# A change to a kernel

A Trainium2 kernel in raw Bass. Each change is traced through the code before it is run; then its result is given, and at the end why.

## The inputs

From the reference program:

~~~python
kernel_name = 'mk_gps_d1_gnn_r8_34b063'
~~~

The reference program's inputs, by name, type and shape:

~~~text
x: float32 [6250, 256]
src: int32 [206250]
dst: int32 [206250]
L0_gnn_W: float32 [256, 256]
L0_gnn_b: float32 [256]
L0_mix_w_qkv: float32 [1536, 256]
L0_mix_w_out: float32 [256, 512]
L0_mix_b_out: float32 [256]
L0_ffn_gate_w: float32 [256, 8]
L0_ffn_gate_b: float32 [8]
L0_ffn_w1: float32 [8, 256, 1024]
L0_ffn_b1: float32 [8, 1024]
L0_ffn_w2: float32 [8, 1024, 256]
L0_ffn_b2: float32 [8, 256]
~~~

## The kernel

This version passes the check below. Parts that the changes do not touch are left out, as marked.

~~~python
import concourse.bass as bass
import numpy as np
from concourse import mybir
from collections import namedtuple
from contextlib import ExitStack
F32 = mybir.dt.float32
F32R = mybir.dt.float32r
F16 = mybir.dt.float16
BF16 = mybir.dt.bfloat16
I32 = mybir.dt.int32
ALU = mybir.AluOpType
ACT = mybir.ActivationFunctionType
AX = mybir.AxisListType
P = 128
N = 6250
D = 256
DC = D // P
E = 206250
NB = -(-N // P)
NPAD = NB * P
# ... lines 21 to 37 left out
SLOT = 64
TILES = P // 2
CHUNK = 16
CG = CHUNK // 4
CHUNKS = TILES // CHUNK
GROUP = 4
SLOTS = TILES // GROUP
# ... lines 45 to 50 left out
NE = 8
# ... lines 52 to 60 left out
NQ = NB // 2
EPS = 1e-5
KV_C = 22
H_LATE = {KV_C: (21, 22, 23, *range(24, 35)), KV_C + 1: (*range(35, 40), *range(9)), NQ: (9, 10, 11, *range(40, NB))}
H_POOL = range(12, 21)
N_LATE = sum(len(t) for t in H_LATE.values())
H_TILES = 3
N_TILES = N_LATE - len(H_LATE[NQ]) + H_TILES
HPLACES = (0, 2)
# ... lines 70 to 73 left out
EB = 7
# ... lines 75 to 82 left out
DG = D + NE
GROUPS = ((0, CT // 2), (CT // 2, CT // 4), (CT // 2 + CT // 4, CT - CT // 2 - CT // 4))
UPS = len(GROUPS) * FC
Y_STEPS = 2
NY = 4
# ... lines 88 to 94 stand in the diff
        return ctx.enter_context(nc.sbuf_tensor(name, shape, dt))
    def sem(name):
        return ctx.enter_context(nc.semaphore(name))
    def dram(name, shape, dt=F32):
        return nc.dram_tensor(name, shape, dt, kind="Internal").ap()
    src_pad = dram("src_pad", (E + SLOT,), I32)
# ... lines 101 to 106 stand in the diff
    reg_a = room(early, "reg_a", [P, NB * D])
    reg_c = room(early, "reg_c", [P, 8832])
    reg_e = room(early, "reg_e", [P, 4448])
# ... lines 110 to 116 left out
    reg_b = sb("reg_b", [P, NB * D])
    reg_d = sb("reg_d", [P, 3328])
    xn_all = reg_a[:, 0:NB * D].rearrange("p (t d) -> p t d", t=NB)
    ATN = NB * P // 2
    AT = [reg_a[:, k * ATN:(k + 1) * ATN].bitcast(F16).rearrange("p (h d) -> p h d", h=NB) for k in range(2)]
    HIN, LON = CHUNK * 2 * NB // 2, CHUNK * P // 2
    o = 2 * ATN
# ... lines 124 to 132 stand in the diff
    gx = [reg_b[:, 2 * WN + k * GXN:2 * WN + (k + 1) * GXN].rearrange("p (c d) -> p c d", c=CT) for k in range(2)]
# ... lines 134 to 152 left out
    for _ in range(HBUF):
# ... lines 154 to 182 left out
    slot_src = reg_d[:, 0:NB * SLOT].bitcast(I32).rearrange("p (b j) -> p b j", b=NB)
# ... lines 184 to 190 left out
    v_sb = reg_e[:, 3104:4128].rearrange("p (m d) -> p m d", m=2)
# ... lines 192 to 197 stand in the diff
    mix_inv = reg_e[:, 2560:2560 + DG]
# ... lines 199 to 203 left out
    iota_k = sb("iota_k", [P, SLOT])
    ident = sb("ident", [P, P])
# ... lines 206 to 220 left out
    row_f, row_i = sb("row_f", [P, NB]), sb("row_i", [P, NB], I32)
# ... lines 222 to 227 stand in the diff
    x_idx = sb("x_idx", [P, 1], I32)
# ... lines 229 to 232 left out
    deg_rs = sb("deg_rs", [P, NB])
# ... lines 234 to 236 left out
    norm_bc, gnn_b_bc = sb("norm_bc", [P, D]), sb("gnn_b_bc", [P, D])
    mix_bc, b_out_bc = sb("mix_bc", [P, DG]), sb("b_out_bc", [P, D])
    gate_w_sb = sb("gate_w_sb", [P, DC, NE])
    gate_b_bc = sb("gate_b_bc", [P, NE])
# ... lines 241 to 263 left out
        for _ in range(n - 1):
# ... lines 265 to 275 left out
    bank = [ctx.enter_context(nc.psum_tensor(f"bank{k}", [P, 512], F32)) for k in range(8)]
# ... lines 277 to 286 left out
    agg_ps = bank[0:2]
    tile_ps = [bank[k] for k in (2, 5, 6, 3)]
# ... lines 289 to 294 left out
    total_ps = bank[2][:, 3 * NE:4 * NE]
# ... lines 296 to 302 stand in the diff
    edge_set, end_ready, degin_set, degT_ready, more_set, more_out = (
        sem(n) for n in ("edge_set", "end_ready", "degin_set", "degT_ready", "more_set", "more_out"))
    slots_in, key_int = sem("slots_in"), sem("key_int")
# ... lines 306 to 309 left out
    deg_set = sem("deg_set")
# ... lines 311 to 329 stand in the diff
    unit_set, unit_hi, unit_lo = sem("unit_set"), sem("unit_hi"), sem("unit_lo")
# ... lines 331 to 335 left out
    fin_mix, fin_relu, fin_ss, fin_nr, fin_var, fin_sd2, fin_xn2, fin_xn2T, fin_xn2T_out, fin_xn2_hi, fin_xn2_lo = (
        sem(n) for n in ("fin_mix", "fin_relu", "fin_ss", "fin_nr", "fin_var", "fin_sd2", "fin_xn2",
                         "fin_xn2T", "fin_xn2T_out", "fin_xn2_hi", "fin_xn2_lo"))
    fin_gate, tok_st, out_st = sem("fin_gate"), sem("tok_st"), sem("out_st")
    route_d, route_exp, route_hot, route_cum, slot_hot, slot_used, inv_added = (
        sem(n) for n in ("route_d", "route_exp", "route_hot", "route_cum", "slot_hot", "slot_used", "inv_added"))
# ... lines 342 to 348 left out
        sem(n) for n in ("xT_ready", "xT_hi_set", "xT_lo_set", "up_ready", "hid_full_set", "hid_hi_set", "hid_lo_set"))
    down_ready, y_read, y_scaled, y_dve, y_fixed, y_ready = (
        sem(n) for n in ("down_ready", "y_read", "y_scaled", "y_dve", "y_fixed", "y_ready"))
# ... lines 352 to 366 left out
        first = next(places)
        for _ in range(n - 1):
# ... lines 369 to 374 left out
    last_fin = Finish(
        one(D), halves(place_of(D)), one(D), one(D), one(D), one(TOKW), halves(reg_c[:, 0:D]),
        halves(reg_c[:, D:2 * D]), [place_of(D)], *(place_of(1) for _ in range(6)), [place_of(6)], one(2),
        bank[3][:, 0:D].rearrange("p (m d) -> p m d", m=1), halves(bank[5][:, 0:D]))
    rooms = iter(range(2 * D, LON))
    def of_three(n):
        at = [next(rooms) for _ in range(3 * n)]
# ... lines 382 to 391 left out
    def fin_of(q):
# ... lines 393 to 399 stand in the diff
        def pairs(with_rounds):
            if ahead:
                ahead()
                blocks(with_rounds)
            def pair(q):
                gnn(q * 2 + 3, 1, lambda place: first(q, place), with_rounds)
                gnn(q * 2 + 4, 0, lambda place: second(q, place), with_rounds)
            pair(0)
            with eng.Fori(1, NQ - 2) as q:
                pair(q)
            pair(NQ - 2)
        if not ahead:
            blocks(True)
        all_rounds = eng.value_load(more_at[0:1, NB:NB + 1], min_val=0, max_val=XMAX)
# ... lines 414 to 420 stand in the diff
        pair(0)
        with eng.Fori(0, KV_C // 2 - 1) as i:
            pair(i * 2 + 1, 1)
            pair(i * 2 + 2, 0)
# ... lines 425 to 430 stand in the diff
        return isinstance(b, int) and b == n
    def blocks_of(q):
        return 1 if isinstance(q, int) and q == NQ else 2
    def head_cols(h):
        return slice(h * INNER, (h + 1) * INNER)
    def apart(eng):
        eng.sem_inc(passed, 1)
# ... lines 438 to 445 left out
    def sum_part(s):
        return range((s - 1) * NB // (SLOTS - 1), s * NB // (SLOTS - 1)) if s else range(0)
    def last_block(b):
        return fixed(b, NB - 1)
    def h_tiles(q, half):
        first = sum(len(t) for p, t in H_LATE.items() if p < q)
# ... lines 452 to 463 left out
    def if_filled(eng, count, g, work, signals, also=None):
# ... lines 465 to 476 left out
        t0, n = GROUPS[g]
# ... lines 478 to 485 left out
    def _(sp):
# ... lines 487 to 507 left out
        sp.dma_start(wq[:, :, :], wv[:, 0:IC, :]).then_inc(w_in2, 16)
# ... lines 509 to 517 stand in the diff
                n = LAST if rows is x_bias or rows is out else P
            rows = rows[ds(first, n), :]
# ... lines 520 to 584 left out
    def _(pool):
# ... lines 586 to 601 left out
        for half in range(2):
            at = slice(half * DH, (half + 1) * DH)
            g.memset(center[at, at], -1.0 / DH).then_inc(pool_c, 1)
        pool.wait_ge(pool_c, 9)
# ... lines 606 to 616 stand in the diff
        mark(utri[:, :], ALU.is_gt, 0, 1.0, [[-1, P]], 1).then_inc(consts, 1)
        mark(valid[:, :], ALU.is_gt, LAST, 0.0, [[0, 1]], -1).then_inc(consts, 1)
        mark(next_row[:, :], ALU.not_equal, -1, 1.0, [[-1, P]], 1).then_inc(consts, 1)
# ... lines 620 to 640 left out
        def chain(ins):
            n_edge[0] += 1
            ins.then_inc(edge_pool, 1)
            pool.wait_ge(edge_pool, n_edge[0])
# ... lines 645 to 684 left out
        def more(b, rounds):
            def work(r):
# ... lines 687 to 699 left out
                g.indirect_dma_start(out=x_src[:, :], out_offset=None, in_=src_table,
                                     in_offset=bass.IndirectOffsetOnAxis(ap=x_idx[:, 0:1], axis=0)
                                     ).then_inc(x_in_s, 16)
            more_rounds(pool, rounds, work)
        def h_part(tiles):
# ... lines 705 to 712 stand in the diff
        g.dma_start(x_bias[:, :], b_out.rearrange("(a d) -> a d", a=1).to_broadcast([N, D]), accum_op=ALU.add
# ... lines 714 to 719 left out
        def gnn(b, k, fin, with_rounds=True):
            if with_rounds and not fixed(b, 0):
# ... lines 722 to 728 stand in the diff
        pool.wait_ge(out_st, 16 * (NQ + 2))
# ... lines 730 to 733 left out
        def take(k, c, sem_in):
            nc.gpsimd.indirect_dma_start(out=gx[k][:, c, :], out_offset=None, in_=tok_rows[:, :],
                                         in_offset=bass.IndirectOffsetOnAxis(ap=take_idx[k][:, c:c + 1], axis=0),
# ... lines 737 to 803 left out
    def _(act):
# ... lines 805 to 890 left out
        def kv_pair(q, k, rows=0):
# ... lines 892 to 915 left out
        def roots():
            act.wait_ge(deg_set, 1)
            a.activation(deg_sd[:, :], deg[:, :], ACT.Sqrt, scale=HSCALE ** 2).then_inc(deg_rt, 1)
            act.wait_ge(degin_set, 2)
            a.activation(in_sd[:, :], rin[:, :], ACT.Sqrt, scale=HSCALE ** 2).then_inc(deg_rt, 1)
# ... lines 921 to 927 stand in the diff
# ... lines 928 to 989 left out
        def gnn(b, k, fin, with_rounds=True):
            if fixed(b, 1):
                act.wait_ge(h_pool, len(H_POOL))
                act.wait_ge(more_out, 1)
                act.wait_ge(deg_ok, 2)
            for s in range(SLOTS):
                act.wait_ge(tile_ready, b * SLOTS + s + 1)
                apart(act)
                tile_evac(k, s, s % len(tile_ps)).then_inc(tile_out, 1)
                if s == 2 and not last_block(b):
                    key_evac(b + 1, 1 - k)
                if fin:
                    fin(s)
            if not fixed(b, 0):
                more(b - 1, 1 - k, rounds_of(act, b - 1) if with_rounds else None)
        def prepare(b, s):
            if (b, s) == (0, 9):
                act.wait_ge(mix_prep, MIX["r_ready"])
                for m in range(2):
                    ins = a.activation(r_sb[:, 2 * m:2 * m + 2, :].rearrange("p c d -> p (c d)"), r_ps[m][:, :],
                                       ACT.Copy, scale=1.0 / N)
# ... lines 1011 to 1017 stand in the diff
                act.wait_ge(mix_prep, MIX["mix_max"])
                a.activation(mix_bc[:, :], mix_bc[:, :], ACT.Sqrt).then_inc(mix_prep, 1)
# ... lines 1020 to 1030 stand in the diff
                    ins = a.activation(o.junk[m], o.relu[:, m, :], ACT.Square, accum_out=o.ss[:, m:m + 1])
                ins.then_inc(fin_ss, 1)
            if s == 11:
                act.wait_ge(fin_ss, q + 1)
                a.activation(o.nr[:, 0:w], o.ss[:, 0:w], ACT.Sqrt).then_inc(fin_nr, 1)
        def second(q, s):
            w, o = blocks_of(q), fin_of(q)
            if s == 3:
                act.wait_ge(fin_var, q + 1)
                a.activation(o.sd2[:, 0:w], o.mv[:, 0:w, 1], ACT.Sqrt, bias=eps[:, :]).then_inc(fin_sd2, 1)
            if s == 4:
                act.wait_ge(fin_xn2, q + 1)
                a.activation(o.xn2_hl[:, 0, 0:w, :], o.tok[:, 0:w, 0:D], ACT.Copy, scale=HSCALE).then_inc(fin_xn2_hi, 1)
            if s == 11:
                act.wait_ge(fin_xn2T, q + 1)
                a.activation(o.xn2T[:, :, 0:w, :], o.tp_ps[:, :, 0:w, :], ACT.Copy).then_inc(fin_xn2T_out, 1)
            if s == 15:
                exps(q)
# ... lines 1049 to 1054 left out
        def tail():
# ... lines 1056 to 1065 left out
            for s in (3, 4, 11):
# ... lines 1067 to 1073 stand in the diff
        def high_rows(e, ps):
# ... lines 1075 to 1124 left out
    def _(pe):
        t_ = nc.tensor
# ... lines 1127 to 1167 left out
        def early_steps():
# ... lines 1169 to 1175 stand in the diff
            pe.wait_ge(head_set, 1)
# ... lines 1177 to 1212 left out
        def thirds(out_ps, m, right, left=xnT_t):
# ... lines 1214 to 1281 left out
        def block_keys(b, k):
            pe.wait_ge(key_set, b + 1)
            keys_T(key_t[k][:, 0, :], key_t[k][:, 1, :]).then_inc(key_ready, 1)
        def late_pair(q, k):
            def beside(n):
# ... lines 1287 to 1294 left out
                if (q, n) == (NQ - 1, 0):
                    block_keys(0, 0)
                    pe.wait_ge(more_set, 1)
# ... lines 1298 to 1304 stand in the diff
            if (b, s) == (0, 5):
# ... lines 1306 to 1322 left out
        def build(c, s, bk):
            for i in range(GROUP):
                ins = t_.matmul(tile_ps[bk][:, i * 2 * NB:(i + 1) * 2 * NB], lo_ring[c][:, s % CG * GROUP + i, :],
                                hi_ring[c][:, s % CG * GROUP + i, :], start=True, stop=True)
            return ins
# ... lines 1328 to 1334 stand in the diff
            def work(r):
                pe.wait_ge(x_key, r + 1)
# ... lines 1337 to 1347 left out
                pe.wait_ge(x_tile_out, r * SLOTS + SLOTS)
                apart(pe)
# ... lines 1350 to 1379 stand in the diff
            w, o = blocks_of(q), fin_of(q)
            if s == 5 and not first_pair(q):
                pe.wait_ge(key_out, min(q * 2 + 5, NB) if isinstance(q, int) else q * 2 + 5)
                pe.wait_ge(inv_added, q)
                count(q - 1)
            if s == 6:
                if fixed(q, 0):
                    pe.wait_ge(mix_prep, MIX["mix_set"])
                pe.wait_ge(xT_ld, (q + 1) * 16)
                for m in range(w):
                    ins = thirds(o.mix_ps[:, m, :], m, lambda l, c: mix_hl[:, l, c, 0:D], o.xnT)
                ins.then_inc(fin_mix, 1)
            if s == 14 and not first_pair(q):
                place(q - 1)
# ... lines 1394 to 1416 left out
        def count(q, w=2, o=pair_route):
            pe.wait_ge(route_hot, q + 1)
            for m in range(w):
                t_.matmul(o.cum_ps[:, m, :], utri16[:, :], o.hot[:, m, :], start=True, stop=False)
                for j in range(m):
                    t_.matmul(o.cum_ps[:, m, :], ones16[:, :], o.hot[:, j, :], start=False, stop=False)
                ins = t_.matmul(o.cum_ps[:, m, :], ones16[:, :], routed[:, :], start=False, stop=True)
            ins.then_inc(route_cum, 1)
        def place(q, w=2, o=pair_route):
            pe.wait_ge(slot_hot, q + 1)
            for m in range(w):
                ins = t_.matmul(inv_ps, o.low_hot[:, m, :], o.high_val[:, m, :], start=(m == 0), stop=(m == w - 1))
            ins.then_inc(slot_used, 1)
# ... lines 1430 to 1460 left out
            busy(30)
# ... lines 1462 to 1468 stand in the diff
                    pe.wait_ge(gx_first[p], 32)
# ... lines 1470 to 1524 left out
    def _(dve):
        v_ = nc.vector
        n_pre = [0]
        def link(ins):
            n_pre[0] += 1
            ins.then_inc(dve_pre, 1)
            dve.wait_ge(dve_pre, n_pre[0])
# ... lines 1532 to 1635 left out
        def hist_pair(q, _=0):
# ... lines 1637 to 1650 left out
        def block_ends():
            dve.wait_ge(end_ready, 1)
            v_.tensor_tensor(deg_in[:, :], end_ps, edge_0[:, 0:NB], ALU.subtract).then_inc(degin_set, 1)
# ... lines 1654 to 1672 stand in the diff
            if k == 0:
# ... lines 1674 to 1699 left out
        def late_pair(q, _):
# ... lines 1701 to 1718 left out
            if q == NQ:
                h_low(q, 0)
                mix_input()
                chunk(0, 2, 2).then_inc(tiles_set, 1)
                h_low(q, 1)
# ... lines 1724 to 1741 stand in the diff
                dve.wait_ge(x_in_s, r * 16 + 16)
                left = deg_k[:, ds(b, 1)]
# ... lines 1744 to 1756 left out
                for c in range(CHUNKS):
                    if c:
                        dve.wait_ge(x_tile, r * SLOTS + c * CG)
                    g0 = c * CHUNK
# ... lines 1761 to 1767 stand in the diff
                        dve.wait_ge(tile_ready, b * SLOTS)
                    chunk(k, CHUNKS - 1, RING - 1).then_inc(tiles_set, 1)
                elif not fixed(b, NB - 1):
                    if c == 1:
                        dve.wait_ge(key_out, b + 2)
                    dve.wait_ge(tile_ready, b * SLOTS + c * CG)
# ... lines 1774 to 1792 stand in the diff
# ... lines 1793 to 1800 left out
        def prepare(b, c):
# ... lines 1802 to 1815 left out
            if (b, c) == (2, 3):
# ... lines 1817 to 1828 stand in the diff
                else:
# ... lines 1830 to 1836 stand in the diff
# ... lines 1837 to 1853 left out
        def mix_rows(q):
            w, o = blocks_of(q), fin_of(q)
            dve.wait_ge(fin_mix, q + 1)
            step(v_.tensor_tensor(o.mixed[:, 0:w, :], o.mix_ps[:, 0:w, :],
# ... lines 1858 to 1867 stand in the diff
                dve.wait_ge(fin_sd2, q + 1)
                step(v_.reciprocal(o.rstd[:, 0:w], o.sd2[:, 0:w]), q)
                for m in range(w):
# ... lines 1871 to 1876 stand in the diff
                                        ALU.mult, ALU.subtract).then_inc(fin_xn2_lo, 1)
# ... lines 1878 to 1897 left out
        def add_slots(p):
            dve.wait_ge(inv_added, p + 1)
            dve.wait_ge(slot_used, p + 2)
            v_.tensor_tensor(inv_acc[:, :], inv_acc[:, :], inv_ps, ALU.add).then_inc(inv_added, 1)
        def route(p, q, w=2, o=pair_route):
# ... lines 1903 to 1929 left out
        def tail():
# ... lines 1931 to 1944 left out
# ... lines 1945 to 1951 stand in the diff
            n_inv[0] += 1
            ins.then_inc(inv_dve, 1)
            dve.wait_ge(inv_dve, n_inv[0])
# ... lines 1955 to 2052 left out
~~~

## The check

Each version is built for the chip and then run in the instruction-level simulator with its race detector on. The run must end, and the outputs must be finite and agree with the reference within bounds. A version can fail by a data race, a semaphore race, a deadlock, NaN or inf, wrong values, a read of memory that it has not written, or a refusal by the build. The simulator fills memory that was never written with NaN and refuses most reads of bytes that still belong to an earlier tile. The race detector takes semaphore waits and drains, with what follows from them, as order. Queue order serves between TensorE's matmuls and transposes, except in the row-tile case below; on another engine it does not order a compute instruction's write after an earlier compute instruction's read, whatever the distance. It also counts as data races, when nothing orders them, two engines on one PSUM bank and 32-partition quadrant, reads included; two matmuls from different row tiles of one tiling mode into one bank and quadrant; and two Pool instructions in which different Q7 cores both read or both write the same 16 partitions, the cores being counted from each operand's start partition. A wait on an engine's compute instruction covers its earlier compute instructions. Most reads of SBUF or PSUM bytes last written under another tensor's name are refused, padding included.

## Change 1, to the kernel above

~~~diff
--- before.py
+++ after.py
@@ -88,7 +88,25 @@
 NH = 4
 XB = 6
 XB_ROWS = 250
+GATHERED = (7, 15)
+GB = 2 * len(GATHERED)
+GROUNDS = 56
+GACC = 2
+GSPACE = 28
+HG = 7
+H_GROUPS = (3, 4, 0, 2, 5, 6, 1)
+DENSE = [b for b in range(NB) if b // 2 not in GATHERED]
+AT_POS = {b: p for p, b in enumerate(DENSE)}
+assert NB % HG == 0 and HG * D <= 2048 and GROUNDS % GACC == 0 and GROUNDS <= SLOT
 ROWS_LATE = {1: 2, 2: 3}
+def finish_starts():
+    starts = []
+    for q in range(NQ - 1):
+        ready = 0 if q in GATHERED else (AT_POS[2 * q + 1] + 2) * SLOTS
+        starts.append(max([ready] + [s + GSPACE for s in starts[-1:]]))
+    assert all(s % CG == 0 for s in starts)
+    assert starts[NQ - 2] + 2 * SLOTS == len(DENSE) * SLOTS
+    return starts
 def build(nc, x, src, dst, gnn_w, gnn_b, w_qkv, w_out, b_out, gate_w, gate_b, w1, b1, w2, b2, out):
     ctx = ExitStack()
     def sb(name, shape, dt=F32):
@@ -101,6 +119,7 @@
     xnT_rows = dram("xnT_rows", ((NQ + 1) * P, 4 * D), F16)
     tok_rows = dram("tok_rows", (NPAD, TOKW))
     x_bias = dram("x_bias", (N, D))
+    h_rows = dram("h_rows", (NPAD, D))
     early = ExitStack()
     def room(stack, name, shape, dt=F32):
         return stack.enter_context(nc.sbuf_tensor(name, shape, dt, side="right"))
@@ -124,9 +143,15 @@
     hi_ring = [reg_a[:, o + k * HIN:o + (k + 1) * HIN].bitcast(F16).rearrange("p (t v) -> p t v", t=CHUNK)
                for k in range(RING + 1)]
     o += (RING + 1) * HIN
+    acc = [[[reg_a[:, o + ((g * 2 + m) * GACC + k) * D:o + ((g * 2 + m) * GACC + k + 1) * D] for k in range(GACC)]
+            for m in range(2)] for g in range(2)]
+    o += 4 * GACC * D
+    gat_row = reg_a[:, o:o + 2 * SLOT].bitcast(I32).rearrange("p (m j) -> p m j", m=2)
+    gat_pad = reg_a[:, o + 2 * SLOT:o + 4 * SLOT].rearrange("p (m j) -> p m j", m=2)
+    o += 4 * SLOT
     assert o <= NB * D
     WN = DC * FF
-    h_all = reg_b[:, :].bitcast(F16).rearrange("p (t d) -> p t d", t=NB)
+    h_all = reg_b[:, :].bitcast(F16).rearrange("p (l t d) -> p l t d", l=2, t=NB)
     w1_raw = reg_b[:, 0:WN].rearrange("p (c f) -> p c f", c=DC)
     w2_raw = reg_b[:, WN:2 * WN].rearrange("p (f d) -> p f d", f=FC)
     GXN = CT * TOKW
@@ -192,6 +217,7 @@
     r_sb = reg_e[:, 0:1024].rearrange("p (c d) -> p c d", c=IC)
     bd_sb = reg_e[:, 2048:2560].rearrange("p (c d) -> p c d", c=IC)
     g_s, relu_h, mixed = (reg_e[:, k * 2 * D:(k + 1) * 2 * D].rearrange("p (m d) -> p m d", m=2) for k in range(1, 4))
+    g_alt = reg_e[:, 0:2 * D].rearrange("p (m d) -> p m d", m=2)
     tok_t = reg_e[:, 2048:2048 + 2 * TOKW].rearrange("p (m d) -> p m d", m=2)
     mix_f = reg_e[:, 1024:1024 + DC * DG].rearrange("p (c d) -> p c d", c=DC)
     mix_sq = reg_e[:, 1552:1552 + DG].bitcast(BF16).rearrange("p (c d) -> p c d", c=DC)
@@ -222,6 +248,7 @@
     row_e, row_less = sb("row_e", [P, NB]), sb("row_less", [P, NB])
     edge_0, edge_i = sb("edge_0", [P, NB + 1]), sb("edge_i", [P, NB], I32)
     deg_in, deg_k = sb("deg_in", [P, NB]), sb("deg_k", [P, NB])
+    slots_free = sb("slots_free", [NB, 1])
     most, most_i, more_r = sb("most", [NB, 1]), sb("most_i", [NB, 1], I32), sb("more_r", [NB, 1])
     more_at = sb("more_at", [1, 64], I32)
     in_sd, rin = sb("in_sd", [P, NB]), sb("rin", [P, NB])
@@ -296,7 +323,7 @@
     cum_ps = bank[4][:, 384:384 + 2 * NE].rearrange("p (m e) -> p m e", m=2)
     pads_set, src_in, head_in, pad_src = sem("pads_set"), sem("src_in"), sem("head_in"), sem("pad_src")
     consts, x_in, w_in, pool_c = sem("consts"), [sem(f"x_in{g}") for g in range(4)], sem("w_in"), sem("pool_c")
-    w_in2, ident_set, wkv_in = sem("w_in2"), sem("ident_set"), sem("wkv_in")
+    w_in2, wkv_in = sem("w_in2"), sem("wkv_in")
     head_set, head_cnt, row_set, rows_in = (
         sem("head_set"), sem("head_cnt"), sem("row_set"), sem("rows_in"))
     rows_ok, sums_set = sem("rows_ok"), sem("sums_set")
@@ -311,19 +338,21 @@
     ln_act, ln_var, ln_rec, ln_bias, xn_set = (sem(n) for n in ("ln_act", "ln_var", "ln_rec", "ln_bias", "xn_set"))
     edge_pool = sem("edge_pool")
     h_hi, h_lo, h_pool = sem("h_hi"), sem("h_lo"), sem("h_pool")
-    dve_pre, b_in, gw_in = sem("dve_pre"), sem("b_in"), sem("gw_in")
+    dve_pre, gw_in = sem("dve_pre"), sem("gw_in")
     xnT_set, hw_ready, hw_out = sem("xnT_set"), sem("hw_ready"), sem("hw_out")
     passed, base_set, kv_v = sem("passed"), sem("base_set"), sem("kv_v")
     key_set, key_ready, key_out, tiles_set, tile_ready, tile_out = (
         sem(n) for n in ("key_set", "key_ready", "key_out", "tiles_set", "tile_ready", "tile_out"))
     agg_done, agg_out = sem("agg_done"), sem("agg_out")
-    x_pool, x_in_s, x_dve, x_key, x_keyT, x_keyT_out, x_tiles, x_tile, x_tile_out, x_done = (
-        sem(n) for n in ("x_pool", "x_in_s", "x_dve", "x_key", "x_keyT", "x_keyT_out", "x_tiles", "x_tile",
-                         "x_tile_out", "x_done"))
+    h_stored, idx_set, acc_out = sem("h_stored"), sem("idx_set"), sem("acc_out")
+    x_done = sem("x_done")
+    either = [sem(f"round_or_gather{n}") for n in range(9)]
+    x_pool, x_in_s, x_dve, x_key, x_keyT, x_keyT_out, x_tiles, x_tile, x_tile_out = either
+    acc_in = [[[either[(g * 2 + m) * GACC + k] for k in range(GACC)] for m in range(2)] for g in range(2)]
+    sparse_dve = either[8]
     kvT_ready, kvT_out, xnT_st = sem("kvT_ready"), sem("kvT_out"), sem("xnT_st")
     kv_ready, kv_sq, k_out, kv_dve, kv_root, v_out, dots_done = (
         sem(n) for n in ("kv_ready", "kv_sq", "k_out", "kv_dve", "kv_root", "v_out", "dots_done"))
-    bd_zero = sem("bd_zero")
     wkv_prep, mix_prep = sem("wkv_prep"), sem("mix_prep")
     WKV = {n: i + 1 for i, n in enumerate((
         "sq_set", "n2_ready", "norm_set", "norm_rt"))}
@@ -393,7 +422,17 @@
         return last_fin if isinstance(q, int) and q == NQ else pair_fin
     ds = bass.ds
     XG = [(0, 4), (4, 20), (24, 24)]
-    def main_phase(eng, gnn, prepare, first, second, tail, ahead=None):
+    starts = finish_starts()
+    gs_of = [g_s if q in (0, NQ - 2, NQ - 1) or q % 2 == 0 else g_alt for q in range(NQ)]
+    Places = namedtuple("Places", "count route place late")
+    KEYS_AT = 2
+    def places_of(q):
+        keys_at = (KEYS_AT - starts[q]) % SLOTS
+        return Places(8 if keys_at == 6 else 5, 2 if keys_at == 6 else 1, 16 if keys_at == 14 else 14, keys_at == 14)
+    def active(p, s):
+        at = p * SLOTS + s
+        return [(q, at - starts[q]) for q in range(NQ - 1) if 0 <= at - starts[q] < 2 * SLOTS]
+    def main_phase(eng, gnn, prepare, first, second, tail, sparse, ahead=None):
         def blocks(with_rounds):
             for b in range(3):
                 gnn(b, b % 2, lambda place: prepare(b, place), with_rounds)
@@ -414,7 +453,10 @@
         with eng.If(all_rounds > 0):
             pairs(True)
         with eng.Else():
-            pairs(False)
+            if ahead:
+                ahead()
+                blocks(False)
+            sparse()
         tail()
     def kv_phase(eng, early_steps, pair, late_pair):
         early_steps()
@@ -425,6 +467,12 @@
         pair(KV_C - 1, 1)
         for i in range(KV_C, NQ + 1):
             late_pair(i, i % 2)
+    def finish_slot(first, second, p, s):
+        for q, at in active(p, s):
+            if at < SLOTS:
+                first(q, at)
+            else:
+                second(q, at - SLOTS)
     def first_pair(q):
         return isinstance(q, int) and q == 0
     def fixed(b, n):
@@ -509,9 +557,9 @@
         sp.dma_start(x_bias.rearrange("(p j) d -> p (j d)", p=XB_ROWS), x.rearrange("(p j) d -> p (j d)", p=XB_ROWS)
                      ).then_inc(xb_in, 16)
         sp.dma_start(gate_w_sb[:, :, :], gate_w.rearrange("(c p) d -> p c d", p=P)).then_inc(w_in2, 16)
-        sp.dma_start(gnn_b_bc[:, :], gnn_b.rearrange("(a d) -> a d", a=1).to_broadcast([P, D])).then_inc(b_in, 16)
-        sp.dma_start(b_out_bc[:, :], b_out.rearrange("(a d) -> a d", a=1).to_broadcast([P, D])).then_inc(b_in, 16)
-        sp.dma_start(gate_b_bc[:, :], gate_b.rearrange("(a d) -> a d", a=1).to_broadcast([P, NE])).then_inc(b_in, 16)
+        sp.dma_start(gnn_b_bc[:, :], gnn_b.rearrange("(a d) -> a d", a=1).to_broadcast([P, D])).then_inc(w_in2, 16)
+        sp.dma_start(b_out_bc[:, :], b_out.rearrange("(a d) -> a d", a=1).to_broadcast([P, D])).then_inc(w_in2, 16)
+        sp.dma_start(gate_b_bc[:, :], gate_b.rearrange("(a d) -> a d", a=1).to_broadcast([P, NE])).then_inc(w_in2, 16)
         def pair_rows(rows, q):
             first, n = q * (2 * P), 2 * P
             if blocks_of(q) == 1:
@@ -606,11 +654,16 @@
         def mark(out_, op, base, fill, pattern, mult):
             return g.affine_select(out=out_, in_=out_, compare_op=op, fill=fill, base=base, pattern=pattern,
                                    channel_multiplier=mult)
-        mark(ident[:, :], ALU.not_equal, 0, 1.0, [[-1, P]], 1).then_inc(ident_set, 1)
+        mark(ident[:, :], ALU.not_equal, 0, 1.0, [[-1, P]], 1).then_inc(pool_c, 1)
         mark(center, ALU.not_equal, 0, 1.0 - 1.0 / DH, [[-1, P]], 1).then_inc(pool_c, 1)
-        pool.wait_ge(ident_set, 1)
+        pool.wait_ge(pool_c, 10)
         g.tensor_copy(ident16[:, :], ident[:, :]).then_inc(consts, 1)
         g.memset(eps[:, :], EPS).then_inc(consts, 1)
+        g.memset(slots_free[:, :], float(SLOT - 1)).then_inc(pool_c, 1)
+        pool.wait_ge(pool_c, 12)
+        for n, b in enumerate(b for b in range(NB) if b not in AT_POS):
+            mark(slots_free[:, :], ALU.not_equal, -b, float(2 * SLOT - 1 - GROUNDS), [[0, 1]], 1).then_inc(pool_c, 1)
+            pool.wait_ge(pool_c, 13 + n)
         g.iota(node_2[:, :], pattern=[[2 * P, NB]], base=-1, channel_multiplier=2,
                allow_small_or_imprecise_dtypes=True).then_inc(consts, 1)
         mark(fold, ALU.not_equal, 0, 1.0, [[-1, LOW]], 1).then_inc(consts, 1)
@@ -705,8 +758,8 @@
             for t in tiles:
                 left = h_left[:, t % 2, :]
                 chain(g.tensor_scalar(left, xn_all[:, t, :], deg_rs[:, t:t + 1], None, ALU.mult))
-                chain(g.tensor_copy(h_all[:, t, 0:D], left))
-                g.tensor_tensor(h_all[:, t, D:2 * D], left, h_all[:, t, 0:D], ALU.subtract).then_inc(h_pool, 1)
+                chain(g.tensor_copy(h_all[:, 0, t, :], left))
+                g.tensor_tensor(h_all[:, 1, t, :], left, h_all[:, 0, t, :], ALU.subtract).then_inc(h_pool, 1)
                 if t > H_POOL[0]:
                     pool.wait_ge(h_pool, t - H_POOL[0])
         pool.wait_ge(xb_in, 16)
@@ -722,7 +775,40 @@
                 more(b - 1, rounds_of(pool, b - 1))
         def tail():
             more(NB - 1, rounds_of(pool, NB - 1))
-        main_phase(pool, gnn, lambda b, s: None, lambda q, s: None, lambda q, s: None, tail)
+        def sparse():
+            rows = h_rows.rearrange("(p t) d -> p t d", t=NB)
+            pool.wait_ge(h_pool, len(H_POOL))
+            pool.wait_ge(h_lo, 14)
+            for n, t0 in enumerate(HG * i for i in H_GROUPS):
+                if n == 2:
+                    pool.wait_ge(h_lo, 26)
+                if n == 4:
+                    pool.wait_ge(h_lo, N_LATE)
+                g.dma_start(out=rows[:, t0:t0 + HG, :], in_=h_all[:, 0, t0:t0 + HG, :]).then_inc(h_stored, 16)
+            pool.wait_ge(h_stored, 16 * NB // HG)
+            for t0 in (HG * i for i in H_GROUPS):
+                g.dma_start(out=rows[:, t0:t0 + HG, :], in_=h_all[:, 1, t0:t0 + HG, :], accum_op=ALU.add
+                            ).then_inc(h_stored, 16)
+            pool.wait_ge(h_stored, 2 * 16 * NB // HG)
+            landed = [[[0] * GACC for m in range(2)] for _ in range(2)]
+            for i, q in enumerate(GATHERED):
+                pool.wait_ge(idx_set, i + 1)
+                if i >= 2:
+                    pool.wait_ge(acc_out, 2 * i - 2)
+                for j in range(GROUNDS):
+                    for m in range(2):
+                        k = j % GACC
+                        if j >= GACC:
+                            pool.wait_ge(acc_in[i % 2][m][k], 16 * landed[i % 2][m][k])
+                        at = bass.IndirectOffsetOnAxis(ap=slot_src[:, 2 * q + m, j:j + 1], axis=0)
+                        if j < GACC:
+                            ins = g.indirect_dma_start(out=acc[i % 2][m][k], out_offset=None, in_=h_rows, in_offset=at)
+                        else:
+                            ins = g.indirect_dma_start(out=acc[i % 2][m][k], out_offset=None, in_=h_rows, in_offset=at,
+                                                       compute_op=ALU.add)
+                        ins.then_inc(acc_in[i % 2][m][k], 16)
+                        landed[i % 2][m][k] += 1
+        main_phase(pool, gnn, lambda b, s: None, lambda q, s: None, lambda q, s: None, tail, sparse)
         pool.wait_ge(agg_done, NB)
         pool.wait_ge(inv_set, 1)
         pool.wait_ge(tok_st, 16 * (NQ + 2))
@@ -921,7 +1007,7 @@
         def h_high(q, half):
             for _, t in h_tiles(q, half):
                 act.wait_ge(hw_out, t + 1)
-                a.activation(h_all[:, t, 0:D], xn_all[:, t, :], ACT.Copy, scale=deg_rs[:, t:t + 1]).then_inc(h_hi, 1)
+                a.activation(h_all[:, 0, t, :], xn_all[:, t, :], ACT.Copy, scale=deg_rs[:, t:t + 1]).then_inc(h_hi, 1)
         def late_pair(q, k):
             kv_pair(q, k)
             if q == KV_C:
@@ -1011,7 +1097,7 @@
                 ins.then_inc(mix_prep, 1)
             if (b, s) == (1, 3):
                 act.wait_ge(mix_prep, MIX["m_ready"])
-                act.wait_ge(w_in2, 32)
+                act.wait_ge(w_in2, 80)
                 a.activation(mix_f[:, :, 0:D], m_ps[:, :].rearrange("p (c d) -> p c d", c=DC), ACT.Copy)
                 a.activation(mix_f[:, :, D:DG], gate_w_sb[:, :, :], ACT.Copy).then_inc(mix_prep, 1)
             if (b, s) == (2, 1):
@@ -1020,11 +1106,11 @@
             if (b, s) == (2, 8):
                 act.wait_ge(mix_prep, MIX["mix_unit"])
                 a.activation(mix_hl[:, 0], mix_f, ACT.Copy, scale=HSCALE).then_inc(mix_prep, 1)
-        def first(q, s):
+        def first(q, s, gs=None):
             w, o = blocks_of(q), fin_of(q)
             if s == 8:
                 act.wait_ge(fin_scaled, q * 2 + 2)
-                a.activation(o.relu[:, 0:w, :], o.g[:, 0:w, :], ACT.Relu).then_inc(fin_relu, 1)
+                a.activation(o.relu[:, 0:w, :], (o.g if gs is None else gs)[:, 0:w, :], ACT.Relu).then_inc(fin_relu, 1)
             if s == 9:
                 act.wait_ge(fin_relu, q + 1)
                 for m in range(w):
@@ -1067,7 +1153,14 @@
                 second(NQ, s)
             high_w1(0)
             exps(NQ - 1, last_route)
-        main_phase(act, gnn, prepare, first, second, tail)
+        def sparse():
+            act.wait_ge(tile_out, 3 * SLOTS + len(tile_ps))
+            act.sem_inc(tile_out, GB * SLOTS)
+            act.wait_ge(key_out, 4)
+            act.sem_inc(key_out, GB)
+            for p in range(3, len(DENSE)):
+                gnn(p + GB, p % 2, lambda s: finish_slot(lambda q, at: first(q, at, gs_of[q]), second, p, s), False)
+        main_phase(act, gnn, prepare, first, second, tail, sparse)
         def high_w2(e):
             act.wait_ge(w2_in, (e + 1) * 16)
             a.activation(w2_hi[:, :, :], w2_raw, ACT.Copy).then_inc(w2_hi_set, 1)
@@ -1169,7 +1262,7 @@
             pe.wait_ge(consts, 3)
             t_.matmul(hist_ps, zeros16[:, 0:2 * LOW], zeros16[:, 0:HIGH], start=True, stop=False)
             pe.wait_ge(consts, 6)
-            pe.wait_ge(pool_c, 10)
+            pe.wait_ge(pool_c, 11)
             pe.wait_ge(wkv_in, 16)
             for n in range(4):
                 weights(n)
@@ -1298,7 +1391,7 @@
                     t_.matmul(more_ps, more_r[:, :], utri[0:NB, 0:NB], start=True, stop=True).then_inc(degT_ready, 1)
             kv_pair(q, k, beside)
         kv_phase(pe, early_steps, hist_pair, late_pair)
-        pe.wait_ge(w_in2, 32)
+        pe.wait_ge(w_in2, 80)
         def prepare(b, s):
             if (b, s) == (0, 2):
                 pe.wait_ge(mix_prep, MIX["bd_set"])
@@ -1328,7 +1421,7 @@
         def sum_up(k, parts, first=False, last=False):
             for h in parts:
                 for half in range(2):
-                    ins = t_.matmul(agg_ps[k][:, 0:D], AT[k][:, h, :], h_all[:, h, half * D:(half + 1) * D],
+                    ins = t_.matmul(agg_ps[k][:, 0:D], AT[k][:, h, :], h_all[:, half, h, :],
                                     start=(first and h + half == 0), stop=(last and h == NB - 1 and half == 1))
             return ins
         def more(b, k, rounds):
@@ -1350,30 +1443,31 @@
                 sum_up(k, range(NB)).then_inc(x_done, 1)
             more_rounds(pe, rounds, work)
             t_.matmul(agg_ps[k][:, 0:2], zeros16[:, 0:P], zeros16[:, 0:2], start=False, stop=True).then_inc(agg_done, 1)
+        def gnn_slot(b, k, s, fin, with_rounds):
+            if s % CG == 0:
+                pe.wait_ge(tiles_set, b * CHUNKS + (s // CG + 1))
+            pe.wait_ge(tile_out, b * SLOTS + (s + 1))
+            apart(pe)
+            build(s // CG, s, s % len(tile_ps)).then_inc(tile_ready, 1)
+            if s == 2 and not last_block(b):
+                fin(-1)
+                block_keys(b + 1, 1 - k)
+            if not fixed(b, 0) and sum_part(s):
+                if s == 1:
+                    pe.wait_ge(tile_out, b * SLOTS + len(tile_ps))
+                    apart(pe)
+                    pe.wait_ge(agg_out, b)
+                    apart(pe)
+                    if fixed(b, 1):
+                        pe.wait_ge(h_lo, N_LATE)
+                        pe.wait_ge(h_pool, len(H_POOL))
+                ins = sum_up(1 - k, sum_part(s), True, not with_rounds)
+                if s == SLOTS - 1 and not with_rounds:
+                    ins.then_inc(agg_done, 1)
+            fin(s)
         def gnn(b, k, fin, with_rounds=True):
             for s in range(SLOTS):
-                if s % CG == 0:
-                    pe.wait_ge(tiles_set, b * CHUNKS + (s // CG + 1))
-                pe.wait_ge(tile_out, b * SLOTS + (s + 1))
-                apart(pe)
-                build(s // CG, s, s % len(tile_ps)).then_inc(tile_ready, 1)
-                if s == 2 and not last_block(b):
-                    if k == 0:
-                        fin(-1)
-                    block_keys(b + 1, 1 - k)
-                if not fixed(b, 0) and sum_part(s):
-                    if s == 1:
-                        pe.wait_ge(tile_out, b * SLOTS + len(tile_ps))
-                        apart(pe)
-                        pe.wait_ge(agg_out, b)
-                        apart(pe)
-                        if fixed(b, 1):
-                            pe.wait_ge(h_lo, N_LATE)
-                            pe.wait_ge(h_pool, len(H_POOL))
-                    ins = sum_up(1 - k, sum_part(s), True, not with_rounds)
-                    if s == SLOTS - 1 and not with_rounds:
-                        ins.then_inc(agg_done, 1)
-                fin(s)
+                gnn_slot(b, k, s, fin, with_rounds)
             if not fixed(b, 0) and with_rounds:
                 more(b - 1, 1 - k, rounds_of(pe, b - 1))
         def first(q, s):
@@ -1462,7 +1556,40 @@
         def last_sums():
             kv_sums(NQ, 0)
         pe.wait_ge(more_out, 1)
-        main_phase(pe, gnn, prepare, first, second, tail, last_sums)
+        def sparse():
+            pe.wait_ge(tile_ready, 3 * SLOTS)
+            pe.sem_inc(tile_ready, GB * SLOTS)
+            pe.wait_ge(key_ready, 4)
+            pe.sem_inc(key_ready, GB)
+            pe.wait_ge(agg_done, 2)
+            pe.sem_inc(agg_done, GB)
+            counted, placed = 0, 0
+            for p in range(3, len(DENSE)):
+                b = p + GB
+                for s in range(SLOTS):
+                    def fin(place_):
+                        if place_ < 0:
+                            pe.wait_ge(inv_added, placed + 1)
+                            if counted:
+                                pe.wait_ge(slot_hot, counted)
+                    gnn_slot(b, p % 2, s, fin, False)
+                    for q, at in active(p, s):
+                        of = places_of(q)
+                        if q and at in (of.count, of.place):
+                            pe.wait_ge(key_out, min(b + (2 if s >= KEYS_AT else 1), NB))
+                        if q and at == of.count:
+                            count(q - 1)
+                            counted += 1
+                        if q and at == of.place:
+                            place(q - 1)
+                            placed += 1
+                        if at == 6:
+                            if q:
+                                pe.wait_ge(route_hot, q)
+                            first(q, 6)
+                        if at >= SLOTS:
+                            second(q, at - SLOTS)
+        main_phase(pe, gnn, prepare, first, second, tail, sparse, last_sums)
         def rows_T(e, k, ps):
             for p in ps:
                 if fixed(e, 0):
@@ -1654,19 +1781,20 @@
             dve.wait_ge(degin_set, 1)
             v_.tensor_scalar(rin[:, :], deg_in[:, :], 1.0, None, ALU.max).then_inc(degin_set, 1)
             v_.tensor_scalar(deg_k[:, :], deg_in[:, :], KSTEP, -KSTEP / 2, ALU.mult, ALU.add).then_inc(degin_set, 1)
-        def keys(b, k):
+        def keys(b, k, n=None):
             apart(dve)
             src_b = slot_src[:, ds(b, 1), :].rearrange("p a j -> p (a j)")
             v_.tensor_scalar(key_i[:, 0, :], src_b, P - 1, None, ALU.bitwise_and)
             v_.tensor_scalar(key_i[:, 1, :], src_b, 7, None, ALU.logical_shift_right).then_inc(key_int, 1)
-            dve.wait_ge(key_int, b + 1)
+            dve.wait_ge(key_int, (b if n is None else n) + 1)
             apart(dve)
             v_.scalar_tensor_tensor(key_t[k][:, 0, :], iota_k[:, :], deg_k[:, ds(b, 1)], key_i[:, 0, :], ALU.subtract, ALU.max)
             v_.tensor_copy(key_t[k][:, 1, :], key_i[:, 1, :]).then_inc(key_set, 1)
         def rounds():
             dve.wait_ge(degT_ready, 1)
             link(v_.tensor_reduce(out=most[:, :], in_=degT_ps, op=ALU.max, axis=AX.X))
-            link(v_.tensor_scalar(most_i[:, :], most[:, :], float(SLOT - 1), None, ALU.add))
+            dve.wait_ge(pool_c, 12 + GB)
+            link(v_.tensor_tensor(most_i[:, :], most[:, :], slots_free[:, :], ALU.add))
             link(v_.tensor_scalar(most_i[:, :], most_i[:, :], SLOT.bit_length() - 1, None, ALU.logical_shift_right))
             v_.tensor_scalar(more_r[:, :], most_i[:, :], -1.0, 0.0, ALU.add, ALU.max).then_inc(more_set, 1)
         def degrees(k):
@@ -1724,18 +1852,17 @@
         def h_low(q, half):
             for n, t in h_tiles(q, half):
                 dve.wait_ge(h_hi, n + 1)
-                v_.scalar_tensor_tensor(h_all[:, t, D:2 * D], xn_all[:, t, :], deg_rs[:, t:t + 1], h_all[:, t, 0:D],
+                v_.scalar_tensor_tensor(h_all[:, 1, t, :], xn_all[:, t, :], deg_rs[:, t:t + 1], h_all[:, 0, t, :],
                                         ALU.mult, ALU.subtract).then_inc(h_lo, 1)
         def mix_input():
             dve.wait_ge(dots_done, NB + 2)
-            v_.memset(bd_sb, 0.0).then_inc(bd_zero, 1)
-            dve.wait_ge(bd_zero, 1)
+            link(v_.memset(bd_sb, 0.0))
             for half in range(2):
                 r = slice(half * DH, (half + 1) * DH)
                 ins = v_.tensor_copy(bd_sb[r, :, r], dots_ps[r, :].rearrange("p (c d) -> p c d", c=IC)[:, :, r])
             ins.then_inc(mix_prep, 1)
         kv_phase(dve, early_steps, hist_pair, late_pair)
-        dve.wait_ge(b_in, 48)
+        dve.wait_ge(w_in2, 80)
         dve.wait_ge(more_out, 1)
         def more(b, rounds):
             def work(r):
@@ -1761,7 +1888,7 @@
                     marks(lo_ring[RING], iota_v[:, :], x_kT[:, 0, g0:g0 + CHUNK, :], ALU.is_equal)
                     marks(hi_ring[RING], iota_h[:, :], x_kT[:, 1, g0:g0 + CHUNK, :], ALU.is_equal).then_inc(x_tiles, 1)
             more_rounds(dve, rounds, work)
-        def gnn(b, k, fin, with_rounds=True):
+        def gnn(b, k, fin, with_rounds=True, key_block=None):
             for c in range(CHUNKS):
                 if c == 0:
                     if not fixed(b, 0):
@@ -1774,19 +1901,53 @@
                     chunk(1 - k, c - 1, c - 1).then_inc(tiles_set, 1)
                 if c == 1 and not fixed(b, NB - 1) and not fixed(b, NB - 2):
                     dve.wait_ge(key_ready, b + 1)
-                    keys(b + 2, k)
+                    keys(b + 2 if key_block is None else key_block, k, b + 2)
                 fin(c)
             if not fixed(b, 0):
                 more(b - 1, rounds_of(dve, b - 1) if with_rounds else None)
-        def scaled(b, k):
-            out_ = last_fin.g[:, 0, :] if fixed(b, NB - 1) else g_s[:, k, :]
-            dve.wait_ge(agg_done, b + 1)
+        def scaled(b, k, n=None, gs=g_s):
+            out_ = last_fin.g[:, 0, :] if fixed(b, NB - 1) else gs[:, k, :]
+            dve.wait_ge(agg_done, (b if n is None else n) + 1)
             apart(dve)
             v_.scalar_tensor_tensor(out_, agg_ps[k][:, 0:D], rin[:, ds(b, 1)], norm_bc[:, :], ALU.mult, ALU.mult
                                     ).then_inc(agg_out, 1)
-        def biased(q):
-            w, gs = blocks_of(q), fin_of(q).g
-            dve.wait_ge(agg_out, q * 2 + (w + 2))
+        n_sparse = [0]
+        def sparse_step(ins):
+            n_sparse[0] += 1
+            ins.then_inc(sparse_dve, 1)
+            return n_sparse[0]
+        def gathered(i, q, gs):
+            added = []
+            for m in range(2):
+                for k in range(GACC):
+                    dve.wait_ge(acc_in[i % 2][m][k], 16 * (GROUNDS // GACC) * (i // 2 + 1))
+                for k in range(1, GACC):
+                    ins = v_.tensor_tensor(acc[i % 2][m][0], acc[i % 2][m][0], acc[i % 2][m][k], ALU.add)
+                added.append(sparse_step(ins))
+            for m in range(2):
+                dve.wait_ge(sparse_dve, added[m])
+                v_.scalar_tensor_tensor(gs[:, m, :], acc[i % 2][m][0], rin[:, 2 * q + m:2 * q + m + 1], norm_bc[:, :],
+                                        ALU.mult, ALU.mult).then_inc(acc_out, 1)
+        def gather_rows(q):
+            b = 2 * q
+            shape = [P, 2, SLOT]
+            src_b = slot_src[:, b:b + 2, :]
+            def chain(ins):
+                dve.wait_ge(sparse_dve, sparse_step(ins))
+            v_.tensor_scalar(gat_row, src_b, P - 1, None, ALU.bitwise_and)
+            v_.tensor_tensor(gat_pad, iota_k[:, :].unsqueeze(1).to_broadcast(shape),
+                             deg_k[:, b:b + 2].unsqueeze(2).to_broadcast(shape), ALU.subtract)
+            chain(v_.tensor_scalar(src_b, src_b, 7, None, ALU.logical_shift_right))
+            v_.tensor_scalar(gat_pad, gat_pad, 0.0, float(2 * NPAD), ALU.is_gt, ALU.mult)
+            chain(v_.scalar_tensor_tensor(gat_row, gat_row, float(NB), src_b, ALU.mult, ALU.add))
+            chain(v_.tensor_tensor(gat_row, gat_row, gat_pad, ALU.max))
+            v_.tensor_scalar(src_b, gat_row, float(NPAD - 1), None, ALU.min).then_inc(idx_set, 1)
+        def biased(q, gs=None, done=None):
+            w, gs = blocks_of(q), fin_of(q).g if gs is None else gs
+            if done:
+                dve.wait_ge(*done)
+            else:
+                dve.wait_ge(agg_out, q * 2 + (w + 2))
             apart(dve)
             v_.tensor_tensor(gs[:, 0:w, :], gs[:, 0:w, :], gnn_b_bc[:, :].unsqueeze(1).to_broadcast([P, w, D]), ALU.add
                              ).then_inc(fin_scaled, 2)
@@ -1817,12 +1978,13 @@
                 dve.wait_ge(mix_prep, MIX["mix_hi"])
                 v_.scalar_tensor_tensor(mix_hl[:, 1], mix_f, HSCALE, mix_hl[:, 0], ALU.mult, ALU.subtract
                                         ).then_inc(mix_prep, 1)
-        def first(q, c):
+        def first(q, c, sums=None):
             w, o = blocks_of(q), fin_of(q)
-            if c == 0:
+            if c == 0 and not sums:
                 scaled(q * 2 + 1, 1)
             if c == 1:
-                biased(q)
+                biased(q, *(sums or ()))
+            if c == (places_of(q).route if sums else 1):
                 n[0] = 0
                 if not first_pair(q):
                     route(q - 1, q)
@@ -1830,7 +1992,7 @@
                     dve.sem_inc(fin_dve, ROUTE_STEPS)
                 n[0] = ROUTE_STEPS
             if c == 3:
-                if not first_pair(q) and not fixed(q, NQ):
+                if not first_pair(q) and not fixed(q, NQ) and not (sums and places_of(q).late):
                     add_slots(q - 1)
                 if not fixed(q, NQ):
                     mix_rows(q)
@@ -1858,10 +2020,10 @@
                                   mix_bc[:, 0:D].unsqueeze(1).to_broadcast([P, w, D]), ALU.mult), q)
             dve.wait_ge(x_ld, (NQ + 2) * 16 if fixed(q, NQ) else (q + 1) * 16)
             step(v_.tensor_tensor(o.mixed[:, 0:w, :], o.mixed[:, 0:w, :], o.x[:, 0:w, :], ALU.add), q)
-        def second(q, c):
+        def second(q, c, sparse=False):
             w, o = blocks_of(q), fin_of(q)
             if c == 0:
-                if not isinstance(q, int) or q < NQ - 1:
+                if not sparse and (not isinstance(q, int) or q < NQ - 1):
                     dve.wait_ge(fin_relu, q + 1)
                     scaled(q * 2 + 2, 0)
                 n[0] = ROUTE_STEPS + MIX_STEPS
@@ -1871,6 +2033,8 @@
                     ins = v_.tensor_scalar(o.tok[:, m, 0:D], o.tok[:, m, D:2 * D], o.mv[:, m, 0:1], o.rstd[:, m:m + 1],
                                            ALU.subtract, ALU.mult)
                 ins.then_inc(fin_xn2, 1)
+                if sparse and places_of(q).late and q > 0:
+                    add_slots(q - 1)
             if c == 1:
                 dve.wait_ge(fin_xn2_hi, q + 1)
                 v_.scalar_tensor_tensor(o.xn2_hl[:, 1, 0:w, :], o.tok[:, 0:w, 0:D], HSCALE, o.xn2_hl[:, 0, 0:w, :],
@@ -1945,7 +2109,39 @@
             choose(NQ - 1, NQ, 3, last_route)
             route(NQ - 1, NQ, 3, last_route)
             add_slots(NQ - 1)
-        main_phase(dve, gnn, prepare, first, second, tail)
+        def sparse():
+            dve.wait_ge(tiles_set, 3 * CHUNKS + CHUNKS - 1)
+            dve.sem_inc(tiles_set, GB * CHUNKS)
+            dve.wait_ge(key_set, 5)
+            dve.sem_inc(key_set, GB)
+            dve.wait_ge(key_int, 5)
+            dve.sem_inc(key_int, GB)
+            dve.wait_ge(agg_out, 3)
+            dve.sem_inc(agg_out, GB)
+            before = [max((p for p in range(q) if gs_of[p] is gs_of[q]), default=-1) for q in range(NQ)]
+            for p in range(3, len(DENSE)):
+                b = p + GB
+                def fin(c):
+                    if c == 0:
+                        of = DENSE[p - 2]
+                        dve.wait_ge(fin_relu, before[of // 2] + 1)
+                        scaled(of, of % 2, b - 2, gs_of[of // 2])
+                    if c == 2 and p - 3 < len(GATHERED):
+                        gather_rows(GATHERED[p - 3])
+                    for q, at in active(p, c * CG):
+                        if q in GATHERED:
+                            done = (acc_out, 2 * GATHERED.index(q) + 2)
+                        else:
+                            done = (agg_out, AT_POS[2 * q + 1] + GB + 3)
+                        if at == 0 and q in GATHERED:
+                            dve.wait_ge(fin_relu, before[q] + 1)
+                            gathered(GATHERED.index(q), q, gs_of[q])
+                        if at < SLOTS:
+                            first(q, at // CG, (gs_of[q], done))
+                        else:
+                            second(q, at // CG - CHUNKS, True)
+                gnn(b, p % 2, fin, False, DENSE[p + 2] if p + 2 < len(DENSE) else None)
+        main_phase(dve, gnn, prepare, first, second, tail, sparse)
         dve.wait_ge(inv_added, NQ + 1)
         n_inv = [0]
         def chain(ins):
~~~

### Trace

1. Hunks in order.
- Constants: `GATHERED = (7, 15)`, `GB = 4`, `DENSE`, `AT_POS`, `finish_starts`.
- `h_rows` in DRAM.
- `acc`, `gat_row`, `gat_pad` in reg_a; `h_all` becomes `(l t d)`.
- `g_alt` in reg_e; `slots_free` in SBUF.
- `ident_set`, `b_in`, `bd_zero` are folded into `pool_c`, `w_in2`, `dve_pre`. `x_*` semaphores are shared with `acc_in` and `sparse_dve` through `either`.
- `main_phase` Else branch calls `sparse()`; `finish_slot`, `places_of`, `active` are added.
- Pool: `slots_free` marks, new h layout, `sparse` (store, accumulate, gather).
- ACT: h layout, `w_in2` 80, `gs`, `sparse`.
- PE: `pool_c` 11, h layout, `gnn_slot`, `sparse`.
- DVE: `keys(n)`, `rounds`, `scaled`, `gathered`, `gather_rows`, `biased`, `first`, `second`, `sparse`.

2. Do the asserts hold? NB = 49 and NQ = 24. DENSE has 45 blocks, with positions 0..13, then block 16 at 14, block 32 at 28, block 48 at 44. Starts: q0 48, q1 80, q6 240, q7 268, q8 296, q9 324, q10 352, q13 436, q14 464, q15 492, q16 520, q19 604, q21 660, q22 688. All are multiples of 4, and 688 + 32 = 720 = 45*16. The asserts hold.

3. Does reg_a have room? It holds 12544 words. 2*ATN = 6272 and HIN = 784. RING is left out. The ring indices in `chunk` and `build` (0..3) suggest 4, which gives 5*784 = 3920 and o = 10192. Adding 2048 gives 12240, and adding 256 gives 12496, below 12544. `assert o <= NB * D` is met on that reading.

4. Semaphore merging. `w_in2` is waited at 80 = 5*16, its full count if the left-out load and the four printed ones are all; each reader uses the total. `pool_c`: nine before ident, ident and center make 11, PE waits for 11; the Pool wait for 10 after two increments could count center for ident only if completion were out of order, and Pool's queue is strict FIFO. `slots_free` memset makes 12, four marks make 16 = `12 + GB`, which `rounds` awaits. That also closes.

5. Which branch runs? `rounds` computes (most + 63) >> 6 minus 1, or (most + 71) >> 6 minus 1 for gathered blocks. The latter stays 0 while the degree is at most 56. E/N = 33 on average, so a block of 128 rows stays below that for ordinary random edges. The Else branch with `sparse()` is the one expected to run.

6. Offsets on counters. DVE: after b = 2, `tiles_set` is 15 = 3*4+3, then +16. `key_set` 5 becomes 9. `agg_out` is awaited at 3 and gains 4. At p = 3, b = 7, PE waits `tiles_set` >= 29, while 31 is present. ACT waits 52 on `tile_out` before adding 64, and key_out 4 comes from block 3. PE's b = 7 waits fit. The last trip p = 44 gives b = 48, `last_block` true, no key. The counts agree.

7. h store. Groups 3 and 4 cover tiles 21..34, and the first 14 late tiles are exactly those. Groups 0 and 2 need 0..6 and 14..20: 14 + 5 + 7 = 26, and Pool's tiles are covered by `h_pool`. The cast F16 to F32 and `accum_op` go from GpSimd, as the Trainium skill's DMA page requires. The accumulate follows `pool.wait_ge(h_stored, 16 * NB // HG)`, a full 112. Node t*128+p is row p*49+t, matching `(src & 127)*NB + (src >> 7)`.

8. Gather accumulators. Each (i, m, k) has its own semaphore; before an adding gather the previous one is awaited by `landed`. The final count is 28*16, equal to `16 * (GROUNDS // GACC)`. acc overlays xn tiles 39..48; Pool has awaited `h_lo` N_LATE, and those reads precede it. Padding indices go to row 6271, a padding node. Whether its h is zero depends on the left-out load of x, so this stays open.

9. `gather_rows`, first trip p = 3, c = 2, q = 7, blocks 14 and 15. In issue order on VectorE:
 (a) `v_.tensor_scalar(gat_row, src_b, P - 1, None, ALU.bitwise_and)` reads src_b, with no increment.
 (b) `gat_pad` = iota_k minus deg_k, with no increment.
 (c) `chain(v_.tensor_scalar(src_b, src_b, 7, None, ALU.logical_shift_right))` writes src_b.
 Is (c) ordered after the read in (a)? `chain` evaluates the instruction first and only then calls `dve.wait_ge(sparse_dve, ...)`, so the wait stands behind (c). Between (a) and (c) there is no wait and no drain. By the check's rule, queue order on VectorE does not order a write after an earlier read. Both touch slot_src[:, 14:16, :], the same bytes of reg_d. Nothing orders them.

10. Could some earlier wait help? A wait in front of (a) cannot cover (a)'s own read, and (b) carries none. Pool's `h_part` shows how the passing code treats the pattern: it alternates `h_left[:, t % 2, :]` and waits `h_pool` before rewriting a half.

11. The rest of `gather_rows`: `gat_pad` in place comes after the wait on (c), which covers (b). The multiply-add reads gat_row and src_b and is chained. The max is chained, so the final write of src_b follows the read in the multiply-add. `idx_set` then releases Pool. Only the pair (a), (c) is loose.

12. `gathered`: the add of k = 1 into acc[..][0] follows both `acc_in` waits. The scaled read waits for `added[m]`. `g_s` or `g_alt` is rewritten only after `fin_relu` of `before[q]`. `biased` waits for `acc_out` 2 or 4. These hold.

13. Weighing. The unordered write of src_b after the read in (a) exists on every trip through `gather_rows`, whatever the timing, and first occurs at p = 3. The padding row's value would matter only in the result, later. No stall or refusal by the build was found. The forecast is a data race on slot_src.

Verdict before the run: it fails with a data race (chance of passing: 14 in 100).

### Result

The version passed the check. It also gave the right result on a Trainium2 chip.

## Why change 1 passed

A near version failed with a data race:

~~~text
RaceCondition: Single-core race (core 0)
READ(reg_b) without proper synchronization with prior op WRITE(reg_b) which is Pool instruction #193, but this READ is only synchronized with Pool instructions through #192. The current op is SDMA packets on SWDGE queue 0 (qPoolDynamic) engines 0,1,2,3,4,5,6,7,8,9,10,11,12,13,14,15 (#109 on engine 0).
Prior Instruction I-763 :  PL TensorTensor wait:S[edge_pool]>=33 out=[dt.float16@reg_b_set+17664:[[25088, 128], [1, 256]]] in=[dt.float32@reg_c_set+5120:[[8832, 128], [1, 256]], dt.float16@reg_b_set+5120:[[25088, 128], [1, 256]]] op=AluOpType.subtract  update:S[h_pool]++1
[cut]
~~~

From that version to this one (the hunks that bear on the fault; 6 others are left out):

~~~diff
--- before.py
+++ after.py
@@ -773,4 +778,5 @@
         def sparse():
             rows = h_rows.rearrange("(p t) d -> p t d", t=NB)
+            pool.wait_ge(h_pool, len(H_POOL))
             pool.wait_ge(h_lo, 14)
             for n, t0 in enumerate(HG * i for i in H_GROUPS):
~~~

The new h store most easily breaks on the last tile that Pool prepares. Inside `h_part`, the wait is `pool.wait_ge(h_pool, t - H_POOL[0])`. For t = 20 it asks for 8, while tile 20's subtract makes the ninth increment. `h_lo` does not count Pool's tiles. `sparse` therefore opens with `pool.wait_ge(h_pool, len(H_POOL))`, which is 9.

The near version lacked that line. Its message names I-763, Pool #193, `op=AluOpType.subtract`, writing `reg_b_set+17664`. 17664 - 12544 = 5120 = 20*256, so this is `h_all[:, 1, 20, :]`. The reader on qPoolDynamic is likely the accumulating store of group 2, tiles 14 to 20; the message does not quote it. Synchronization reached only #192, likely the chained copy that makes tile 20's high half. Queue position on Pool did not order the DMA after #193; the rule comes from the message.

The trace's pair in `gather_rows`, a read of `src_b` and then the in-place shift, stands in the version that passed. The failing message shows a qPoolDynamic read of reg_b, so the Else branch likely ran. No report followed, although the stated rule on a write after an earlier read would count it. Why the detector stayed silent is not shown. For the chip, the Trainium skill's VectorE page describes a pipeline flush after each op, but adds that a next op that is not held starts earlier. The chip result was right, which does not by itself prove an order.

The trace in hindsight. Steps 9 and 13 went wrong. It took `v_.tensor_scalar(gat_row, src_b, P - 1, None, ALU.bitwise_and)` followed by `chain(v_.tensor_scalar(src_b, src_b, 7, None, ALU.logical_shift_right))` as a race on every schedule. The missing wait was read correctly, but that the checker must report it rested on its stated rule alone, and the run disagrees. The FIFO queue of VectorE is no answer under that rule, and the pipeline flush on the VectorE page is no explicit drain, so neither explains the silence.

Step 10 read `h_part` correctly: its `h_pool` wait puts the rewrite of a half of `h_left` after the earlier reads of that half. That such a wait stands there does not show that the detector reports the pair in `gather_rows`.

Step 7 settled the real risk in half a clause, "Pool's tiles are covered by `h_pool`", without counting 8 against 9 or quoting the new wait. The printed loop shows both numbers.

Step 4 spoke of a left-out load on `w_in2`, but all five are printed: the load of `wq` stands in the kernel and the other four in the diff. Step 8 placed `acc` on tiles 39 to 48; 10192 to 12240 words is tiles 39 to 47. No step traced `places_of`, which step 1 only lists, or the new wait on `slot_hot` with `counted`, though they bear on when `count`, `route` and `add_slots` run.

To carry over. When a DMA newly reads a buffer filled by several engines, compare each producer's final increment with the largest value waited for; a loop's trailing wait can leave the last write uncovered even on the queue that issues the DMA.
